# A change to a kernel

A Trainium2 kernel in raw Bass. Each change is traced through the code before it is run; then its result is given, and at the end why.

## The inputs

From the reference program:

~~~python
kernel_name = 'mk_macaron_d1_jaxref_r8_d56d55'
_drawn_inputs = setup_inputs
def setup_inputs(seed: int=0):
    np.random.seed(seed)
    _w = jnp.asarray
    def _L0_attn_setup():
        import jax, jax.numpy as jnp
        import numpy as np
        import math
        N_EMBD = 128
        N_HEAD = 16
        BLOCK_SIZE = 128
        B, T = (4, 128)
        key = jax.random.key(seed)
        ks = jax.random.split(key, 7)
        C = N_EMBD
        return {'x': jax.random.normal(ks[0], (B, T, C), dtype=jnp.float32), 'Wqk': jax.random.normal(ks[1], (C, 2 * C), dtype=jnp.float32) * 0.02, 'bqk': jnp.zeros((2 * C,), dtype=jnp.float32), 'Wgate': jax.random.normal(ks[2], (C, N_HEAD), dtype=jnp.float32) * 0.02, 'bgate': jnp.zeros((N_HEAD,), dtype=jnp.float32), 'Wproj': jax.random.normal(ks[3], (C, C), dtype=jnp.float32) * 0.02, 'bproj': jnp.zeros((C,), dtype=jnp.float32)}
    _L0_attn_in = _L0_attn_setup()
    def _L0_ffn_setup():
        import jax, jax.numpy as jnp
        import numpy as np
        B, T, D, E = (4, 128, 128, 8)
        HD = 4 * D
        key = jax.random.key(seed)
        k1, k2, k3, k4 = jax.random.split(key, 4)
        std = 0.5 * D ** (-0.5)
        bound = 3.0 ** 0.5 * std
        x = jax.random.normal(k1, (B, T, D), dtype=jnp.float32)
        router_w = jax.random.normal(k2, (E, D), dtype=jnp.float32) * 0.02
        expert_fc = jax.random.uniform(k3, (E, D, HD), dtype=jnp.float32, minval=-bound, maxval=bound)
        expert_proj = jax.random.normal(k4, (E, D, HD), dtype=jnp.float32) * 0.02
        return {'x': x, 'router_w': router_w, 'expert_fc': expert_fc, 'expert_proj': expert_proj}
    _L0_ffn_in = _L0_ffn_setup()
    _d = {'L0_attn_x': _L0_attn_in['x'], 'L0_attn_Wqk': _L0_attn_in['Wqk'], 'L0_attn_bqk': _L0_attn_in['bqk'], 'L0_attn_Wgate': _L0_attn_in['Wgate'], 'L0_attn_bgate': _L0_attn_in['bgate'], 'L0_attn_Wproj': _L0_attn_in['Wproj'], 'L0_attn_bproj': _L0_attn_in['bproj'], 'L0_ffn_router_w': _L0_ffn_in['router_w'], 'L0_ffn_expert_fc': _L0_ffn_in['expert_fc'], 'L0_ffn_expert_proj': _L0_ffn_in['expert_proj']}
    _x0 = _d['L0_attn_x']
    _d['L0_attn_x'] = jax.random.normal(jax.random.fold_in(jax.random.key(seed), 1), (8, 512, 128), dtype=_x0.dtype)
    del _x0
    return _d
def setup_inputs(seed=0):
    import zlib
    import numpy as np
    out = dict(_drawn_inputs(seed))
    spreads = {'L0_attn_bqk': (0.0, 0.8), 'L0_attn_bgate': (0.0, 0.8), 'L0_attn_bproj': (0.0, 0.1)}
    factors = {'L0_attn_Wqk': 8.0, 'L0_attn_Wgate': 8.0, 'L0_attn_Wproj': 8.0}
    for name, (base, spread) in spreads.items():
        noise = np.random.default_rng([zlib.crc32(name.encode()), seed]).standard_normal(out[name].shape)
        drawn = base * np.exp(spread * noise) if base else spread * noise
        out[name] = jnp.asarray(drawn.astype(out[name].dtype))
    for name, factor in factors.items():
        out[name] = (out[name] * factor).astype(out[name].dtype)
    return out
~~~

## The kernel

This version passes the check below. Parts that the changes do not touch are left out, as marked.

~~~python
import concourse.bass as bass
from concourse import mybir
from contextlib import ExitStack
B, T, C = 8, 512, 128
N_TILES = B * T // 128
N_HEADS, HEAD = 16, 8
WINDOWS = [max(4, 128 // 2 ** h) for h in range(N_HEADS)]
DENSE = 4
LIGHT = N_HEADS - DENSE
LC = LIGHT * HEAD
SHIFTS = 4
E, HID = 8, 512
KT = HID // 128
SEG = ((slice(0, 12), slice(12, N_TILES)), (slice(0, 20), slice(20, N_TILES)))
SEG_TILES = [[s.stop - s.start for s in segs] for segs in SEG]
MOST = max(max(n) for n in SEG_TILES)
NBS = [[n + E - 1 for n in ns] for ns in SEG_TILES]
BLOCK0 = [(0, n[0]) for n in NBS]
NB = sum(NBS[0])
SCALE = HEAD ** -0.5
EPS = 1e-5
BIG = 1e30
NP = NB // 2
CROSS = [n[0] // 2 for n in NBS]
LQ, DK, LK, GL = 0, LC, LC + DENSE * HEAD, LC + C
QKG = LC + C + N_HEADS
UNITS = 7
RG = 2
GROUPS = N_TILES // RG
LN1 = (slice(0, 6), slice(6, 12), slice(12, 22), slice(22, N_TILES))
LN2 = (slice(0, 12), slice(12, 20), slice(20, N_TILES))
LN_TILES = max(s.stop - s.start for s in (*LN1, *LN2))
OUT_BANK = (2, 6)
ROW = 2 * C + 1
NO_TOKEN = 2.0
PAD = 8
PREV = [min(w, 128) for w in WINDOWS[:DENSE]]
SCORE_AT = []
for h in range(DENSE):
    SCORE_AT.append((h // 2, 0 if h % 2 == 0 else 128 + PREV[h - 1]))
BANK_COLS = [sum(128 + PREV[h] for h in (0, 1)), sum(128 + PREV[h] for h in (2, 3))]
CONST = {"ident": 128, "below": 128, "first_of_ties": E, "block_no": max(max(n) for n in NBS), "full_blocks": MOST,
# ... lines 43 to 47 left out
CONST_COLS = _at
SOON = CONST_AT["mask_first"][0]
def macaron(nc, x_in, w_qkg, b_qkg, w_q4, w_k4, b_q4, b_k4, w_proj, b_proj, w_router, w_fc, w_out, consts, out):
    f32, bf16, i32, u32 = mybir.dt.float32, mybir.dt.bfloat16, mybir.dt.int32, mybir.dt.uint32
    ALU, ACT, AX = mybir.AluOpType, mybir.ActivationFunctionType, mybir.AxisListType
    ds = bass.ds
    ctx = ExitStack()
    with ctx:
        def sb(name, shape, dt=f32):
            return ctx.enter_context(nc.sbuf_tensor(name, shape, dt))
        def sem(name):
            return ctx.enter_context(nc.semaphore(name))
        bank = [ctx.enter_context(nc.psum_tensor(f"bank{i}", [128, 512], f32)) for i in range(8)]
        rows = sb("rows", [128, N_TILES, ROW])
        xn, x, token = rows[:, :, 0:C], rows[:, :, C:2 * C], rows[:, :, 2 * C]
        late = sb("late", [128, N_TILES * C + 2 * DENSE * 256])
        yg = late[:, 0:N_TILES * C].rearrange("p (n c) -> p n c", c=C)
        P = late[:, N_TILES * C:].rearrange("p (u h k) -> p u h k", u=2, h=DENSE)
# ... lines 66 to 69 left out
        rstd = sb("rstd", [128, N_TILES])
# ... lines 71 to 86 left out
        def const(name):
            a, b = CONST_AT[name]
            return cst[:, a:b]
# ... lines 90 to 96 left out
        before = sb("before", [128, E * MOST])
# ... lines 98 to 126 left out
        part = sb("part", [128, SHIFTS, 4, LC])
        part4 = sb("part4", [128, SHIFTS, 4, HEAD])
# ... lines 129 to 133 left out
        osh = sb("osh", [128, 4, LC])
        o4 = sb("o4", [128, 4 * HEAD])
        nmax = sb("nmax", [128, 4, DENSE])
        PT = sb("PT", [128, 2, DENSE, 2, 128])
# ... lines 138 to 147 left out
        rows_d = nc.dram_tensor("rows_d", [NB * 128, C], f32, kind="Internal")
        late_rows_d = nc.dram_tensor("late_rows_d", [NB * 128, ROW], f32, kind="Internal")
        y_d = nc.dram_tensor("y_d", [NB * 128, C], f32, kind="Internal")
        k_d = nc.dram_tensor("k_d", [PAD + B * T, LC], f32, kind="Internal")
# ... lines 152 to 165 left out
        step_s = sem("vector_step")
        xres_s = sem("residual_updated")
        cent_s = sem("rows_centred")
        sq_s = sem("squares_ready")
        var_s = sem("squares_summed")
        rstd_s = sem("spread_known")
        rt_px_s = sem("route_rows_transposed")
        rt_T_s = sem("route_transposes_copied")
        logit_s = sem("logits_ready")
        hot_s = sem("expert_choice_ready")
        rank_s = sem("ranks_ready")
        slot_s = sem("slots_ready")
        scat_s = [sem(f"rows_scattered{n}") for n in range(2)]
# ... lines 179 to 204 left out
        ptc_s = sem("dense_probs_copied")
        pv_s = sem("dense_outputs_ready")
        lprod_s = sem("light_products_ready")
        lsc_s = sem("light_scores_ready")
        lp_s = sem("light_probs_ready")
        lpart_s = sem("light_parts_ready")
        gl_s = sem("gate_logits_ready")
        ge_s = sem("gates_ready")
        gated_s = sem("gated_ready")
        gp_s = sem("gated_transposed")
        gT_s = sem("gated_copied")
        proj_s = sem("projection_ready")
        att_s = sem("attention_added")
        out_s = sem("output_stored")
        FILL = 8
        EARLY_OUT = 12
        LATE = ((0, 8), (8, NBS[1][0]), (NBS[1][0], NB))
        def placed(f, h):
            return sum(SEG_TILES[g][h] for g in range(f + 1))
        def probs_after(i, n):
            return 16 * i + 4 + 2 * n
        def batch(i):
            return slice(4 * i, 4 * i + 4)
        def len_of(tiles):
            return tiles.stop - tiles.start
        def runs(lo, hi, alone):
            cuts = sorted({lo, hi, *(c for a in alone for c in (a, a + 1) if lo <= c <= hi)})
            return list(zip(cuts, cuts[1:]))
        def ahead(i, n, k):
            i, n = i + (n + k) // UNITS, (n + k) % UNITS
            return (i, n) if i < B else None
        def unit(n):
            if n == 0:
                return 0, [(h, h * 128, 128) for h in range(DENSE)]
            t, k = (n + 1) // 2, (n - 1) % 2
            return t, [(h, SCORE_AT[h][1], 128 + PREV[h]) for h in (2 * k, 2 * k + 1)]
        block = ctx.enter_context(nc.Block())
        def normalise_batch(eng, i):
            eng.wait_ge(rstd_s, len(SEG[0]) + 1 + [4 * i < tiles.stop for tiles in LN2].index(True))
            if i:
                eng.wait_ge(a_px_s, i)
            eng.tensor_tensor(xb[:, :, :], xn[:, ds(i * 4, 4), :],
                              rstd[:, ds(i * 4, 4)].unsqueeze(2).to_broadcast([128, 4, C]), ALU.mult).then_inc(xb_s, 1)
        def light_products(eng, i, u):
            lq = qkg[:, u, :, LQ:LQ + LC]
            eng.wait_ge(ks_s[u], (i // 2 + 1) * 32 * SHIFTS)
            if i:
                eng.wait_ge(lsc_s, i)
            eng.tensor_tensor(prod4[:, :, :, :], ks4[:, u, :, :, :],
                              lq[:, :, 0:HEAD].unsqueeze(1).to_broadcast([128, SHIFTS, 4, HEAD]), ALU.mult)
            eng.tensor_tensor(prod[:, :, :, :], ks[:, u, :, :, :],
                              lq.unsqueeze(1).to_broadcast([128, SHIFTS, 4, LC]), ALU.mult).then_inc(lprod_s, 1)
        def light_parts(eng, i, u):
            eng.wait_ge(lp_s, i + 1)
            eng.tensor_tensor(part4[:, :, :, :].rearrange("p s t d -> p (s t) d"),
                              ks4[:, u, :, :, :].rearrange("p s t d -> p (s t) d"),
                              pl4[:, 0:SHIFTS, :, 0].rearrange("p s t -> p (s t)").unsqueeze(2).to_broadcast(
                                  [128, SHIFTS * 4, HEAD]), ALU.mult)
            eng.tensor_tensor(part[:, :, :, :].rearrange("p s t (h d) -> p (s t h) d", d=HEAD),
                              ks[:, u, :, :, :].rearrange("p s t (h d) -> p (s t h) d", d=HEAD),
                              pl4[:, SHIFTS:, :, :].rearrange("p s t h -> p (s t h)").unsqueeze(2).to_broadcast(
                                  [128, SHIFTS * 4 * LIGHT, HEAD]), ALU.mult).then_inc(lpart_s, 1)
        @block.sync
        def _(sp):
            for n, tiles in enumerate(LN1):
                sp.dma_start(x[:, tiles, :], x_v[:, tiles, :]).then_inc(x_in_s[n], 16)
                if n == 0:
                    sp.dma_start(cst[:, 0:SOON], consts[:, 0:SOON]).then_inc(const_s, 16)
                    sp.dma_start(wr[:, :], w_router).then_inc(route_w_s, 16)
# ... lines 274 to 282 left out
            for dst, src in ((wqkg, w_qkg), (wq4, w_q4), (wk4, w_k4), (bq4, b_q4), (bk4, b_k4), (wproj, w_proj)):
                sp.dma_start(dst[:, :], src).then_inc(att_w_s, 16)
            sp.dma_start(bqkg[:, :], b_qkg.to_broadcast([128, QKG])).then_inc(att_w_s, 16)
            sp.dma_start(bproj[:, :], b_proj.to_broadcast([128, C])).then_inc(att_w_s, 16)
            def load(f, j):
                src = late_rows_d[ds(j * 256, 256), 0:C] if f else rows_d[ds(j * 256, 256), :]
                sp.dma_start(xs[:, :, :], src.rearrange("(u p) c -> p u c", p=128)).then_inc(ld_s, 16)
            def load_late(f, k):
                if f:
                    a, b = LATE[k]
                    sp.dma_start(xid[:, a:b, :], late_rows_d[a * 128:b * 128, C:].rearrange("(n p) c -> p n c", p=128)
                                 ).then_inc(xid_s[k], 16)
            def store(f, j, v):
                if f:
                    return
                sp.wait_ge(y_s, 2 * j + v + 1)
                sp.dma_start(y_d[ds(j * 256 + v * 128, 128), :], ys[:, v, :]).then_inc(st_s[v], 16)
            def ffn(f):
                def step(j, first=False, last=False):
                    if not first:
                        store(f, j - 1, 1)
                    if not last:
                        sp.wait_ge(px_s, j + (NP * f + 2))
                        load(f, j + 2)
                    store(f, j, 0)
                sp.wait_ge(scat_s[0], 16 * placed(f, 0))
                load(f, 0)
                load_late(f, 0)
                sp.wait_ge(px_s, NP * f + 1)
                load(f, 1)
                load_late(f, 1)
                step(0, first=True)
                with sp.Fori(1, CROSS[f] - 2) as j:
                    step(j)
                sp.wait_ge(scat_s[1], 16 * placed(f, 1))
                load_late(f, 2)
                with sp.Fori(CROSS[f] - 2, NP - 2) as j:
                    step(j)
                step(NP - 2, last=True)
                step(NP - 1, last=True)
                store(f, NP - 1, 1)
# ... lines 324 to 339 left out
            for i in range(B):
                keys(i, i % 2)
                a, b = i * FILL, min((i + 1) * FILL, NB)
                if a < b:
                    sp.dma_start(late_rows_d[a * 128:b * 128, :].rearrange("(p n) c -> p n c", p=128),
                                 no_token.unsqueeze(1).to_broadcast([128, b - a, ROW])).then_inc(no_token_s, 16)
            ffn(1)
            sp.wait_ge(out_s, 16 * NB)
        @block.gpsimd
        def _(pool):
            pool.memset(yg[:, 0:NP, :], 0.0).then_inc(cleared_s, 1)
            pool.memset(ones[:, :], 1.0).then_inc(cleared_s, 1)
            pool.memset(P[:, :, :, :], 0.0).then_inc(cleared_s, 1)
            pool.memset(sc[:, :, :, :], -BIG).then_inc(cleared_s, 1)
            def scatter(f, h):
                pool.wait_ge(slot_s, 2 * f + h + 1)
                for t in range(SEG[f][h].start, SEG[f][h].stop):
                    pool.indirect_dma_start(
                        out=(late_rows_d if f else rows_d)[:, :],
                        out_offset=bass.IndirectOffsetOnAxis(ap=slot[:, t:t + 1].bitcast(u32), axis=0),
                        in_=rows[:, t, :] if f else xn[:, t, :], in_offset=None).then_inc(scat_s[h], 16)
            def put_out(blocks):
                for b in blocks:
                    pool.wait_ge(y_s, 2 * NP + b + 1)
                    pool.indirect_dma_start(
                        out=out_rows, out_offset=bass.IndirectOffsetOnAxis(ap=xid[:, b, C:C + 1].bitcast(u32), axis=0),
                        in_=xid[:, b, 0:C], in_offset=None, bounds_check=B * T - 1, oob_is_err=False).then_inc(out_s, 16)
            def gather(h):
                for v in range(2):
                    pool.wait_ge(st_s[v], 16 * (CROSS[0] + 1 if h == 0 else NP))
                for t in range(SEG[0][h].start, SEG[0][h].stop):
                    pool.indirect_dma_start(
                        out=yg[:, t, :], out_offset=None, in_=y_d[0:(BLOCK0[0][h] + NBS[0][h]) * 128, :],
                        in_offset=bass.IndirectOffsetOnAxis(ap=slot[:, t:t + 1].bitcast(u32), axis=0)
                    ).then_inc(gath_s[t // 4], 16)
            def squares(n, tiles):
                pool.wait_ge(cent_s, n + 1)
                pool.wait_ge(var_s, n)
                pool.tensor_tensor(sq[:, 0:len_of(tiles), :], xn[:, tiles, :], xn[:, tiles, :], ALU.mult).then_inc(sq_s, 1)
            def add_output_bias(n, tiles):
                pool.wait_ge(att_w_s, 16 * 8)
                pool.wait_ge(cent_s, n + 1)
                pool.tensor_tensor(x[:, tiles, :], x[:, tiles, :],
                                   bproj[:, :].unsqueeze(1).to_broadcast([128, len_of(tiles), C]), ALU.add).then_inc(bias_s, 1)
            def window(i):
                if i > 0:
                    light_products(pool, i, i % 2)
                if i + 2 < B:
                    normalise_batch(pool, i + 2)
                if i == 1:
                    squares(6, LN2[2])
                if i + 1 < B:
                    light_parts(pool, i, i % 2)
                if i == 1:
                    add_output_bias(6, slice(LN2[1].start, N_TILES))
            pool.wait_ge(zero_s, 48)
            scatter(0, 0)
            scatter(0, 1)
# ... lines 398 to 401 left out
            add_output_bias(4, LN2[0])
            for i in range(B):
                window(i)
            pool.wait_ge(no_token_s, 16 * -(-NB // FILL))
            scatter(1, 0)
            put_out(range(0, EARLY_OUT))
            scatter(1, 1)
            put_out(range(EARLY_OUT, NB))
        @block.scalar
        def _(act):
            act.preload_act_table(ACT.Exp)
            def squares(n, tiles, at=0):
                act.wait_ge(cent_s, n + 1)
                if at == 0 and n:
                    act.wait_ge(var_s, n)
                act.activation(sq[:, at:at + len_of(tiles), :], xn[:, tiles, :], ACT.Square).then_inc(sq_s, 1)
            def route_copy(f, g, banks):
                m = GROUPS * f + g
                act.wait_ge(rt_px_s, m + 1)
                if m >= 2:
                    act.wait_ge(logit_s, m - 1)
                act.activation(rT[:, m % 2, :], bank[banks[g % 2]][:, 0:RG * 128], ACT.Copy).then_inc(rt_T_s, 1)
            def copy_rows(f, j, v):
                if v == 0:
                    act.wait_ge(px_s, j + (NP * f + 1))
                act.activation(xT[:, v, :], bank[5][:, v * 128:(v + 1) * 128], ACT.Copy).then_inc(xT_s, 1)
            its_expert = [act.alloc_register(f"expert_of_block{v}") for v in range(2)]
            def load_expert(j, v):
                act.reg_load(its_expert[v], expert[0:1, ds(2 * j + v, 1)])
            def copy_weights(v):
                e = act.snap(its_expert[v], min_val=0, max_val=E - 1)
                act.activation(fcb[:, v, :], fc[:, ds(e, 1), :].rearrange("p e h -> p (e h)"), ACT.Copy)
            def squares_of(f, j, v):
                act.wait_ge(r_s, 2 * j + (2 * NP * f + v + 1))
                block_h = hT[:, v, :, :].rearrange("p k c -> p (k c)")
                act.activation(block_h, block_h, ACT.Square).then_inc(hT_s, 1)
# ... lines 438 to 447 left out
                act.wait_ge(h_s, 2 * j + (2 * NP * f + 2))
                copy_weights(1)
                copy_rows(f, j + 1, 1)
                if left > 1:
                    load_expert(j + 2, 0)
                squares_of(f, j, 1)
            def ffn(f, work):
                for v in range(2):
                    load_expert(0, v)
                    if f and v:
                        act.wait_ge(proj_s, B)
                    copy_weights(v)
                    copy_rows(f, 0, v)
                load_expert(1, 0)
                for lo, hi in runs(0, NP - 2, work):
                    for w in work.get(lo, ()):
                        w()
                    if hi > lo + 1:
                        with act.Fori(lo, hi) as j:
                            ffn_step(f, j)
                    else:
                        ffn_step(f, lo)
                ffn_step(f, NP - 2, left=1)
                ffn_step(f, NP - 1, left=0)
            def copy_batch(i):
                act.wait_ge(a_px_s, i + 1)
                act.activation(xnT[:, i % 2, :], bank[6][:, :], ACT.Copy).then_inc(a_xT_s, 1)
            def copy_queries(i, heads):
                act.wait_ge(q_s, i + 1)
                for h in heads:
                    act.activation(qT[:, i % 2, h, :], bank[7][:, :], ACT.Identity, bias=bq4s[:, h:h + 1],
                                   scale=const("head_scale")[:, h:h + 1]).then_inc(qkT_s, 1)
            def copy_keys(i):
                act.wait_ge(k_s, i + 1)
                act.activation(kT[:, i % 2, :], bank[6][:, :], ACT.Identity, bias=bk4[:, 0:1]).then_inc(qkT_s, 1)
# ... lines 483 to 502 left out
            def light_probs(i):
                act.wait_ge(lsc_s, i + 1)
                act.activation(pl[:, :], scm[:, :], ACT.Exp, scale=SCALE).then_inc(lp_s, 1)
            def gates(i):
                act.wait_ge(gl_s, i + 1)
                act.activation(ge[:, i % 2, :, :], gl[:, :, :], ACT.Exp).then_inc(ge_s, 1)
            def copy_gated(i):
                act.wait_ge(gp_s, i + 1)
                act.activation(gT, bank[6][:, :], ACT.Copy).then_inc(gT_s, 1)
# ... lines 512 to 546 left out
            act.activation(maskb[:, :], cst[:, a:b_], ACT.Copy).then_inc(masks_s, 1)
            act.wait_ge(slot_s, 1)
            act.wait_ge(ffn_w_s, 32)
            ffn(0, {CROSS[0] - 2: [lambda: act.wait_ge(slot_s, 2)]})
            act.wait_ge(att_w_s, 16 * 8)
            act.activation(bq4s[:, :], bq4[:, :], ACT.Copy, scale=SCALE).then_inc(bq_s, 1)
# ... lines 553 to 559 left out
                for n in range(UNITS):
                    slot_of(i, n)
            route_copy(1, 12, (2, 2))
            copy_gated(B - 1)
            route_copy(1, 13, (2, 2))
            act.wait_ge(slot_s, 3)
            ffn(1, {0: [lambda: squares(13, batch(B - 2))],
                    1: [lambda: squares(14, batch(B - 1), at=4), lambda: route_copy(1, 14, (2, 2))],
                    2: [lambda: route_copy(1, 15, (2, 2))],
                    CROSS[1] - 2: [lambda: act.wait_ge(slot_s, 4)]})
        @block.vector
        def _(dve):
            steps = [0]
            def step(ins):
                steps[0] += 1
                ins.then_inc(step_s, 1)
                dve.wait_ge(step_s, steps[0])
            def row_sums(tiles):
                step(nc.vector.tensor_reduce(rowsum[:, tiles], x[:, tiles, :], AX.X, ALU.add))
            def over_c(a, tiles):
                return a[:, tiles].unsqueeze(2).to_broadcast([128, tiles.stop - tiles.start, C])
            def centre(tiles, more=False):
                ins = nc.vector.scalar_tensor_tensor(xn[:, tiles, :], over_c(rowsum, tiles), -1.0 / C,
                                                     x[:, tiles, :], ALU.mult, ALU.add)
                if not more:
                    ins.then_inc(cent_s, 1)
            def sum_squares(n, tiles, at, more=False):
                dve.wait_ge(sq_s, n + 1)
                ins = nc.vector.tensor_reduce(var[:, tiles], sq[:, at:at + len_of(tiles), :], AX.X, ALU.add)
                if not more:
                    ins.then_inc(var_s, 1)
            def variance(n, tiles):
                sum_squares(n, tiles, 0)
            def root_guess(n, tiles):
                dve.wait_ge(var_s, n + 1)
                step(nc.vector.tensor_scalar(var[:, tiles], var[:, tiles], 1.0 / C, EPS, ALU.mult, ALU.add))
                step(nc.vector.tensor_scalar(rstd[:, tiles].bitcast(i32), var[:, tiles].bitcast(i32),
                                             -0.5, float(0x5f3759df), ALU.mult, ALU.add))
            def root_step(tiles, last=False):
                near = newton[:, 0:len_of(tiles)]
                step(nc.vector.tensor_tensor(near, rstd[:, tiles], rstd[:, tiles], ALU.mult))
                step(nc.vector.scalar_tensor_tensor(near, near, -0.5, var[:, tiles], ALU.mult, ALU.mult))
                root = nc.vector.scalar_tensor_tensor(rstd[:, tiles], near, 1.5, rstd[:, tiles], ALU.add, ALU.mult)
                if last:
                    root.then_inc(rstd_s, 1)
                else:
                    step(root)
            def spread(n, tiles):
                root_guess(n, tiles)
                for k in range(3):
                    root_step(tiles, last=k == 2)
            def normalise(f, r, tiles):
                dve.wait_ge(rstd_s, r)
                dve.wait_ge(rt_px_s, GROUPS * f + tiles.stop // RG)
                nc.vector.tensor_tensor(xn[:, tiles, :], xn[:, tiles, :], over_c(rstd, tiles), ALU.mult)
            def choose(f, h, b):
                k = SEG_TILES[f][h]
                logits = bank[b][:, 512 - k * E:].rearrange("p (t e) -> p t e", e=E)
                def along(ap):
                    return ap.unsqueeze(2).to_broadcast([128, k, E])
                dve.wait_ge(logit_s, GROUPS * f + SEG[f][h].stop // RG)
                step(nc.vector.tensor_reduce(top[:, 0:k], logits, AX.X, ALU.max))
                step(nc.vector.tensor_tensor(tied[:, 0:k, :], logits, along(top[:, 0:k]), ALU.is_equal))
                step(nc.vector.tensor_tensor(tied[:, 0:k, :], tied[:, 0:k, :],
                                             const("first_of_ties").unsqueeze(1).to_broadcast([128, k, E]), ALU.mult))
                step(nc.vector.tensor_reduce(top2[:, 0:k], tied[:, 0:k, :], AX.X, ALU.max))
                nc.vector.tensor_tensor(hot[:, 0:k, :], tied[:, 0:k, :], along(top2[:, 0:k]),
                                        ALU.is_equal).then_inc(hot_s, 1)
            def by_expert(a, k):
                return a[:, 0:E * k].rearrange("p (e t) -> p e t", e=E)
            def count_blocks(f, h, b):
                k = SEG_TILES[f][h]
                counts = bank[b][:, k * E:2 * k * E].rearrange("p (t e) -> p e t", e=E)
                dve.wait_ge(rank_s, 2 * f + h + 1)
                step(nc.vector.tensor_copy(by_expert(cnt, k), counts))
                step(nc.vector.tensor_tensor_scan(upto[:, 0:E * k], ones[:, 0:E * k], cnt[:, 0:E * k], 0.0, ALU.mult, ALU.add))
                step(nc.vector.tensor_tensor(before[:, 0:E * k], upto[:, 0:E * k], cnt[:, 0:E * k], ALU.subtract))
                step(nc.vector.tensor_tensor(n_tok[:, :], by_expert(upto, k)[:, :, k - 1], by_expert(before, k)[:, :, 0],
                                             ALU.subtract))
                step(nc.vector.tensor_tensor(by_expert(over, k), n_tok[:, :].unsqueeze(2).to_broadcast([128, E, k]),
                                             const("full_blocks")[:, 0:k].unsqueeze(1).to_broadcast([128, E, k]), ALU.is_gt))
                step(nc.vector.tensor_reduce(n_blk[:, :], by_expert(over, k), AX.X, ALU.add))
                step(nc.vector.tensor_tensor_scan(blk_end[:, :], ones[:, 0:E], n_blk[:, :], 0.0, ALU.mult, ALU.add))
            def place_blocks(f, h):
                k, blocks, b0 = SEG_TILES[f][h], NBS[f][h], BLOCK0[f][h]
                step(nc.vector.tensor_tensor(base[:, :], blk_end[:, :], n_blk[:, :], ALU.subtract))
                step(nc.vector.scalar_tensor_tensor(base[:, :], base[:, :], 128.0, by_expert(before, k)[:, :, 0],
                                                    ALU.mult, ALU.subtract))
                step(nc.vector.tensor_tensor(past[:, 0:blocks, :],
                                             const("block_no")[0:1, 0:blocks].unsqueeze(2).to_broadcast([1, blocks, E]),
                                             blk_end[0:1, :].unsqueeze(1).to_broadcast([1, blocks, E]), ALU.is_ge))
                step(nc.vector.tensor_reduce(expert_f[:, 0:blocks], past[:, 0:blocks, :], AX.X, ALU.add))
                step(nc.vector.tensor_scalar(expert[:, b0:b0 + blocks], expert_f[:, 0:blocks], float(E - 1), None, ALU.min))
            def place_tokens(f, h, b):
                k = SEG_TILES[f][h]
                ranks = bank[b][:, 0:k * E].rearrange("p (t e) -> p t e", e=E)
                step(nc.vector.tensor_tensor(by_expert(place, k), by_expert(before, k),
                                             base[:, :].unsqueeze(2).to_broadcast([128, E, k]), ALU.add))
                step(nc.vector.tensor_tensor(slot_e[:, 0:k, :], by_expert(place, k).rearrange("p e t -> p t e"), ranks,
                                             ALU.add))
                step(nc.vector.tensor_tensor(slot_e[:, 0:k, :], slot_e[:, 0:k, :], hot[:, 0:k, :], ALU.mult))
                step(nc.vector.tensor_reduce(slot_f[:, 0:k], slot_e[:, 0:k, :], AX.X, ALU.add))
                nc.vector.tensor_scalar(slot[:, SEG[f][h]], slot_f[:, 0:k], float(BLOCK0[f][h] * 128), None,
                                        ALU.add).then_inc(slot_s, 1)
            def relu(f, j, v):
                dve.wait_ge(h_s, 2 * j + (2 * NP * f + v + 1))
                nc.vector.tensor_scalar(hT[:, v, :, :].rearrange("p k c -> p (k c)"), bank[v][:, :], 0.0, None,
                                        ALU.max).then_inc(r_s, 1)
# ... lines 668 to 685 left out
            def ffn(f, work):
                for lo, hi in runs(0, NP, {0, 1, *work}):
                    if hi > lo + 1:
                        with dve.Fori(lo, hi) as j:
                            ffn_step(f, j)
                    else:
                        between, after = work.get(lo, ((), ()))
                        ffn_step(f, lo, lo == 0, lo == 1, between)
                        for w in after:
                            w()
                copy_out(f, NP - 1, 1)
            def residual(tiles, n):
                for g in range(tiles.start // 4, tiles.stop // 4):
                    dve.wait_ge(gath_s[g], 64)
                nc.vector.scalar_tensor_tensor(x[:, tiles, :], yg[:, tiles, :], 0.5, x[:, tiles, :],
                                               ALU.mult, ALU.add).then_inc(xres_s, 1)
                dve.wait_ge(xres_s, n)
            def add_bias(i, k):
                dve.wait_ge(qkg_p_s, 2 * i + k + 1)
                nc.vector.tensor_tensor(qkg[:, i % 2, 2 * k:2 * k + 2, :],
                                        bank[5][:, 0:2 * QKG].rearrange("p (t c) -> p t c", t=2),
                                        bqkg[:, :].unsqueeze(1).to_broadcast([128, 2, QKG]), ALU.add).then_inc(qkg_s, 1)
# ... lines 708 to 727 left out
            def light_scores(i):
                scm_s = scm[:, :].rearrange("p (s a) -> p s a", s=8)
                sc_s = sc[:, :, :, :].rearrange("p s t h -> p s (t h)")
                step(nc.vector.tensor_reduce(lmax[:, :], sc_s.rearrange("p s a -> p a s"), AX.X, ALU.max))
                nc.vector.tensor_tensor(scm_s, sc_s, lmax[:, :].unsqueeze(1).to_broadcast([128, 8, 4 * LIGHT]),
                                        ALU.subtract).then_inc(lsc_s, 1)
# ... lines 734 to 738 left out
                step(nc.vector.tensor_reduce(gmax[:, :], g, AX.X, ALU.max))
                nc.vector.tensor_tensor(gl[:, :, :], g, gmax[:, :].unsqueeze(2).to_broadcast([128, 4, N_HEADS]),
                                        ALU.subtract).then_inc(gl_s, 1)
            def over_d(a):
                return a.unsqueeze(a.ndim).to_broadcast(list(a.shape) + [HEAD])
            def light_outputs(i):
                dve.wait_ge(lpart_s, i + 1)
                nc.vector.tensor_reduce(o4[:, :], part4[:, :, :, :].rearrange("p s t d -> p (t d) s"), AX.X, ALU.add)
                nc.vector.tensor_reduce(den[:, i % 2, :, DENSE:], pl4.rearrange("p s t h -> p t h s"), AX.X, ALU.add)
                step(nc.vector.tensor_reduce(osh[:, :, :].rearrange("p t c -> p (t c)"),
                                             part[:, :, :, :].rearrange("p s t c -> p (t c) s"), AX.X, ALU.add))
                step(nc.vector.tensor_tensor(osh[:, :, 0:HEAD], osh[:, :, 0:HEAD],
                                             o4[:, :].rearrange("p (t d) -> p t d", d=HEAD), ALU.add))
            def gate(i):
                u = i % 2
                dve.wait_ge(ge_s, i + 1)
                step(nc.vector.tensor_reduce(gsum[:, :], ge[:, u, :, :], AX.X, ALU.add))
                dve.wait_ge(p_s, probs_after(i, UNITS - 1))
                step(nc.vector.tensor_tensor(dg[:, :, :], den[:, u, :, :],
                                             gsum[:, :].unsqueeze(2).to_broadcast([128, 4, N_HEADS]), ALU.mult))
                step(nc.vector.reciprocal(rc[:, :, :], dg[:, :, :]))
                step(nc.vector.tensor_tensor(fac[:, :, :], ge[:, u, :, :], rc[:, :, :], ALU.mult))
                if i:
                    dve.wait_ge(gp_s, i)
                nc.vector.tensor_tensor(gated[:, :, DENSE * HEAD:].rearrange("p t (h d) -> p t h d", d=HEAD),
                                        osh[:, :, :].rearrange("p t (h d) -> p t h d", d=HEAD),
                                        over_d(fac[:, :, DENSE:]), ALU.mult)
                dve.wait_ge(pv_s, 4 * i + 4)
                nc.vector.tensor_tensor(gated[:, :, 0:DENSE * HEAD].rearrange("p t (h d) -> p t h d", d=HEAD),
                                        bank[4][:, 0:4 * DENSE * HEAD].rearrange("p (t h d) -> p t h d", t=4, d=HEAD),
                                        over_d(fac[:, :, 0:DENSE]), ALU.mult).then_inc(gated_s, 1)
            def attended(i):
                dve.wait_ge(proj_s, i + 1)
                dve.wait_ge(bias_s, 1 if i < LN2[0].stop // 4 else 2)
                nc.vector.tensor_tensor(x[:, ds(i * 4, 4), :], bank[7][:, :].rearrange("p (t c) -> p t c", t=4),
                                        x[:, ds(i * 4, 4), :], ALU.add).then_inc(att_s, 1)
            def half_attended(i):
                dve.wait_ge(att_s, i)
# ... lines 777 to 788 left out
            def slot_of(i, n):
# ... lines 790 to 812 left out
                    light_scores(i)
                if i >= 2:
                    if n == 2:
                        variance(7 + i - 2, batch(i - 2))
                    if n == 5 and i + 1 < B:
                        spread(7 + i - 2, batch(i - 2))
                    if n == 6 and i + 1 < B:
                        normalise(1, len(SEG[0]) + len(LN2) + 1 + i - 2, batch(i - 2))
                if (i, n) in besides:
                    besides[i, n]()
            dve.wait_ge(const_s, 16)
            dve.wait_ge(cleared_s, 4)
            dve.wait_ge(x_in_s[0], 16)
            row_sums(LN1[0])
# ... lines 827 to 834 left out
            sum_squares(1, LN1[1], LN1[0].stop)
            spread(1, SEG[0][0])
            choose(0, 0, 4)
            dve.wait_ge(x_in_s[3], 16)
            row_sums(LN1[3])
            centre(LN1[3])
            normalise(0, 1, SEG[0][0])
            count_blocks(0, 0, 4)
            place_blocks(0, 0)
            place_tokens(0, 0, 4)
            variance(2, LN1[2])
            variance(3, LN1[3])
            spread(3, SEG[0][1])
            choose(0, 1, 3)
            normalise(0, 2, SEG[0][1])
            count_blocks(0, 1, 3)
            place_blocks(0, 1)
            place_tokens(0, 1, 3)
            def add_early(i):
                return lambda: residual(batch(i), i + 1)
            def sum_early(i):
                return lambda: row_sums(batch(i))
            def centre_early(i):
                return lambda: centre(batch(i), more=i < 2)
            def squares_early(i):
                return lambda: sum_squares(4, batch(i), 4 * i, more=i < 2)
            def root_early(last=False):
                return lambda: root_step(LN2[0], last)
            ffn(0, {NP - 8: ([add_early(0)], [add_early(1)]),
# ... lines 864 to 890 left out
            row_sums(batch(B - 1))
            centre(batch(B - 1))
            def late_loaded(k):
                return lambda: dve.wait_ge(xid_s[k], 16)
            def root_late(last_step=False):
                return lambda: root_step(last, last_step)
            ffn(1, {0: ([late_loaded(0)], [lambda: sum_squares(13, batch(B - 2), 0)]),
                    1: ((), [lambda: sum_squares(14, batch(B - 1), 4)]),
                    2: ([lambda: root_guess(14, last)], [root_late()]),
                    3: ([root_late()], [lambda: choose(1, 1, 2)]),
                    LATE[1][0] // 2: ([root_late(True), late_loaded(1)], [lambda: normalise(1, len(SEG[0]) + len(LN2) + B - 2, last)]),
                    5: ((), [lambda: count_blocks(1, 1, 2)]),
                    6: ([lambda: place_blocks(1, 1)], [lambda: place_tokens(1, 1, 2)]),
                    CROSS[1]: ([late_loaded(2)], ())})
        @block.tensor
        def _(pe):
            def route_turn(f, g, banks):
                m = GROUPS * f + g
                if f == 0:
                    pe.wait_ge(cent_s, 1 + [RG * g < tiles.stop for tiles in LN1].index(True))
                else:
                    pe.wait_ge(cent_s, len(LN1) + len(LN2) + 1 + RG * g // 4)
                if f == 1 and RG * g == SEG[1][1].start:
                    pe.wait_ge(slot_s, 3)
                if m > 1:
                    pe.wait_ge(rt_T_s, m - (banks[0] != banks[1]))
                for k in range(RG):
                    mm = pe.transpose(bank[banks[g % 2]][:, k * 128:(k + 1) * 128], xn[:, RG * g + k, :], ident)
                mm.then_inc(rt_px_s, 1)
            def route_logits(f, g, b):
                m = GROUPS * f + g
                tiles = SEG[f][RG * g >= SEG[f][1].start]
                pe.wait_ge(rt_T_s, m + 1)
                for k in range(RG):
                    at = 512 - (tiles.stop - RG * g - k) * E
                    mm = pe.matmul(bank[b][:, at:at + E], rT[:, m % 2, k * 128:(k + 1) * 128], wr[:, :],
                                   start=True, stop=True)
                mm.then_inc(logit_s, 1)
            def rank(f, h, b):
                pe.wait_ge(hot_s, 2 * f + h + 1)
                cols = SEG_TILES[f][h] * E
                choice = hot[:, 0:SEG_TILES[f][h], :].rearrange("p t e -> p (t e)")
                pe.matmul(bank[b][:, 0:cols], const("below"), choice, start=True, stop=True)
                pe.matmul(bank[b][:, cols:2 * cols], ones[:, 0:128], choice, start=True, stop=True).then_inc(rank_s, 1)
            def turn_rows(f, j):
                pe.wait_ge(ld_s, (j + (NP * f + 1)) * 16)
                for v in range(2):
                    mm = pe.transpose(bank[5][:, v * 128:(v + 1) * 128], xs[:, v, :], ident)
                mm.then_inc(px_s, 1)
# ... lines 940 to 963 left out
            def ffn(f, work):
                pe.wait_ge(ffn_w_s, 32)
                turn_rows(f, 0)
                ffn_step(f, 0, first=True)
                for lo, hi in runs(1, NP - 1, work):
                    for w in work.get(lo, ()):
                        w()
                    if hi > lo + 1:
                        with pe.Fori(lo, hi) as j:
                            ffn_step(f, j)
                    else:
                        ffn_step(f, lo)
                for w in work.get(NP - 1, ()):
                    w()
                ffn_step(f, NP - 1, last=True)
                second_products(f, NP - 1, 1)
# ... lines 980 to 986 left out
            def dense_queries(i):
                pe.wait_ge(a_xT_s, i + 1)
                if i >= 3:
                    pe.wait_ge(att_s, i - 2)
                pe.matmul(bank[7][:, :], wq4[:, :], xnT[:, i % 2, :], start=True, stop=True).then_inc(q_s, 1)
            def dense_keys(i):
                pe.matmul(bank[6][:, :], wk4[:, :], xnT[:, i % 2, :], start=True, stop=True).then_inc(k_s, 1)
# ... lines 994 to 1042 left out
            def turn_gated(i):
                pe.wait_ge(gated_s, i + 1)
                pe.wait_ge(qkT_s, (DENSE + 1) * min(i + 3, B))
                for t in range(4):
                    mm = pe.transpose(bank[6][:, t * 128:(t + 1) * 128], gated[:, t, :], ident)
                mm.then_inc(gp_s, 1)
            def project(i):
                pe.wait_ge(gT_s, i + 1)
                for t in range(4):
                    mm = pe.matmul(bank[7][:, t * 128:(t + 1) * 128], gT[:, t * 128:(t + 1) * 128], wproj[:, :],
                                   start=True, stop=True)
                mm.then_inc(proj_s, 1)
# ... lines 1055 to 1117 left out
            route_logits(1, 12, 2)
            route_turn(1, 13, (2, 2))
            project(B - 1)
            route_logits(1, 13, 2)
            def last_added():
                pe.wait_ge(att_s, B)
            ffn(1, {1: [last_added, lambda: route_turn(1, 14, (2, 2))],
                    2: [lambda: route_logits(1, 14, 2), lambda: route_turn(1, 15, (2, 2))],
                    3: [lambda: route_logits(1, 15, 2)],
                    5: [lambda: rank(1, 1, 2)]})
def kernel(**inputs):
    import numpy as np
    import concourse.bacc as bacc
    from concourse import mybir as mb
    from concourse.bass_utils import run_bass_kernel_spmd as run
    a = {k.split("_", 1)[1]: np.ascontiguousarray(v) for k, v in inputs.items()}
    wqk, bqk = a["attn_Wqk"], a["attn_bqk"]
    def spread_heads(w):
        z = np.zeros((w.shape[0], 32 - HEAD), w.dtype)
        return np.concatenate([p for h in range(DENSE) for p in (w[:, h * HEAD:(h + 1) * HEAD], z)], axis=1)
    p = np.arange(128)
    key = np.arange(-128, 128)
    lag = p[:, None] - key[None, :]
    off = [np.where((lag >= 0) & (lag < w), 0.0, -BIG) for w in WINDOWS[:DENSE]]
    o = np.arange(7, -1, -1)
    light = np.where(p[:, None, None] < o[None, :, None], -BIG, np.zeros((128, 8, LIGHT)))
    consts = {
        "ident": np.eye(128), "below": np.triu(np.ones((128, 128)), 1),
        "mask_first": np.concatenate([m[:, 128:] for m in off], axis=1),
        "mask_rest": np.concatenate([m[:, 128 - v:] for m, v in zip(off, PREV)], axis=1),
        "light_mask": light.reshape(128, -1),
        "first_of_ties": np.tile(np.arange(E, 0, -1), (128, 1)),
        "block_no": np.tile(np.arange(max(max(n) for n in NBS)), (128, 1)),
        "full_blocks": np.tile(128 * np.arange(MOST), (128, 1)),
        "token": p[:, None] + 128 * np.arange(N_TILES)[None, :],
        "head_scale": SCALE * (p[:, None] // 32 == np.arange(DENSE)[None, :]),
    }
    consts = np.concatenate([consts[n] for n in CONST], axis=1).astype(np.float32)
    no_bias = np.zeros(HEAD, bqk.dtype)
    b_q4 = np.concatenate([spread_heads(np.concatenate([bqk[h * HEAD:(h + 1) * HEAD] if g == h else no_bias
                                                        for g in range(DENSE)])[None, :]).reshape(128, 1)
                           for h in range(DENSE)], axis=1)
    arrays = {
        "x": a["attn_x"],
        "w_qkg": np.concatenate([wqk[:, DENSE * HEAD:], a["attn_Wgate"]], axis=1),
        "b_qkg": np.concatenate([bqk[DENSE * HEAD:], a["attn_bgate"]])[None, :],
        "w_q4": spread_heads(wqk[:, :C]), "w_k4": spread_heads(wqk[:, C:]),
        "b_q4": b_q4, "b_k4": spread_heads(bqk[None, C:]).reshape(128, 1),
        "w_proj": a["attn_Wproj"], "b_proj": a["attn_bproj"][None, :],
        "w_router": a["ffn_router_w"].T, "w_fc": a["ffn_expert_fc"],
        "w_out": a["ffn_expert_proj"].transpose(0, 2, 1), "consts": consts,
    }
    arrays = {k: np.ascontiguousarray(v) for k, v in arrays.items()}
    nc = bacc.Bacc("TRN2", target_bir_lowering=False, num_devices=1)
    args = [nc.dram_tensor(f"in_{n}", v.shape, mb.dt.from_np(v.dtype), kind="ExternalInput").ap() for n, v in arrays.items()]
    out = nc.dram_tensor("out_rows", (B, T, C), mb.dt.float32, kind="ExternalOutput").ap()
    macaron(nc, *args, out)
    r = run(nc, [{f"in_{n}": v for n, v in arrays.items()}], core_ids=[0])
    return r.results[0]["out_rows"]
~~~

## The check

Each version is built for the chip and then run in the instruction-level simulator with its race detector on. The run must end, and the outputs must be finite and agree with the reference within bounds. A version can fail by a data race, a semaphore race, a deadlock, NaN or inf, wrong values, a read of memory that it has not written, or a refusal by the build. The simulator fills memory that was never written with NaN and refuses most reads of bytes that still belong to an earlier tile. The race detector takes semaphore waits and drains, with what follows from them, as order. Queue order serves between TensorE's matmuls and transposes, except in the row-tile case below; on another engine it does not order a compute instruction's write after an earlier compute instruction's read, whatever the distance. It also counts as data races, when nothing orders them, two engines on one PSUM bank and 32-partition quadrant, reads included; two matmuls from different row tiles of one tiling mode into one bank and quadrant; and two Pool instructions in which different Q7 cores both read or both write the same 16 partitions, the cores being counted from each operand's start partition. A wait on an engine's compute instruction covers its earlier compute instructions. Most reads of SBUF or PSUM bytes last written under another tensor's name are refused, padding included.

## Change 1, to the kernel above

~~~diff
--- before.py
+++ after.py
@@ -169,6 +169,7 @@
         sq_s = sem("squares_ready")
         var_s = sem("squares_summed")
         rstd_s = sem("spread_known")
+        norm_s = sem("rows_normalised")
         rt_px_s = sem("route_rows_transposed")
         rt_T_s = sem("route_transposes_copied")
         logit_s = sem("logits_ready")
@@ -208,6 +209,7 @@
         lsc_s = sem("light_scores_ready")
         lp_s = sem("light_probs_ready")
         lpart_s = sem("light_parts_ready")
+        losh_s = sem("light_outputs_summed")
         gl_s = sem("gate_logits_ready")
         ge_s = sem("gates_ready")
         gated_s = sem("gated_ready")
@@ -217,7 +219,7 @@
         att_s = sem("attention_added")
         out_s = sem("output_stored")
         FILL = 8
-        EARLY_OUT = 12
+        EARLY_OUT = 6
         LATE = ((0, 8), (8, NBS[1][0]), (NBS[1][0], NB))
         def placed(f, h):
             return sum(SEG_TILES[g][h] for g in range(f + 1))
@@ -264,6 +266,17 @@
                               ks[:, u, :, :, :].rearrange("p s t (h d) -> p (s t h) d", d=HEAD),
                               pl4[:, SHIFTS:, :, :].rearrange("p s t h -> p (s t h)").unsqueeze(2).to_broadcast(
                                   [128, SHIFTS * 4 * LIGHT, HEAD]), ALU.mult).then_inc(lpart_s, 1)
+            eng.wait_ge(lpart_s, 2 * i + 1)
+            eng.tensor_tensor(part[:, 0:2, :, :], part[:, 0:2, :, :], part[:, 2:4, :, :], ALU.add).then_inc(lpart_s, 1)
+            eng.wait_ge(lpart_s, 2 * i + 2)
+            if i:
+                eng.wait_ge(gated_s, i)
+            eng.tensor_tensor(osh[:, :, :], part[:, 0, :, :], part[:, 1, :, :], ALU.add).then_inc(losh_s, 1)
+        def normalise(eng, f, r, tiles):
+            eng.wait_ge(rstd_s, r)
+            eng.wait_ge(rt_px_s, GROUPS * f + tiles.stop // RG)
+            eng.tensor_tensor(xn[:, tiles, :], xn[:, tiles, :],
+                              rstd[:, tiles].unsqueeze(2).to_broadcast([128, len_of(tiles), C]), ALU.mult).then_inc(norm_s, 1)
         @block.sync
         def _(sp):
             for n, tiles in enumerate(LN1):
@@ -352,6 +365,7 @@
             pool.memset(P[:, :, :, :], 0.0).then_inc(cleared_s, 1)
             pool.memset(sc[:, :, :, :], -BIG).then_inc(cleared_s, 1)
             def scatter(f, h):
+                pool.wait_ge(norm_s, 2 + SEG[1][0].stop // 4 + h if f else h + 1)
                 pool.wait_ge(slot_s, 2 * f + h + 1)
                 for t in range(SEG[f][h].start, SEG[f][h].stop):
                     pool.indirect_dma_start(
@@ -388,6 +402,8 @@
                     normalise_batch(pool, i + 2)
                 if i == 1:
                     squares(6, LN2[2])
+                if i >= 3:
+                    normalise(pool, 1, len(SEG[0]) + len(LN2) + 1 + i - 3, batch(i - 3))
                 if i + 1 < B:
                     light_parts(pool, i, i % 2)
                 if i == 1:
@@ -405,6 +421,7 @@
             pool.wait_ge(no_token_s, 16 * -(-NB // FILL))
             scatter(1, 0)
             put_out(range(0, EARLY_OUT))
+            normalise(pool, 1, len(SEG[0]) + len(LN2) + 1 + SEG[1][0].stop // 4, SEG[1][1])
             scatter(1, 1)
             put_out(range(EARLY_OUT, NB))
         @block.scalar
@@ -451,14 +468,17 @@
                 if left > 1:
                     load_expert(j + 2, 0)
                 squares_of(f, j, 1)
-            def ffn(f, work):
+            def ffn(f, work, before=()):
                 for v in range(2):
                     load_expert(0, v)
                     if f and v:
                         act.wait_ge(proj_s, B)
                     copy_weights(v)
+                load_expert(1, 0)
+                for w in before:
+                    w()
+                for v in range(2):
                     copy_rows(f, 0, v)
-                load_expert(1, 0)
                 for lo, hi in runs(0, NP - 2, work):
                     for w in work.get(lo, ()):
                         w()
@@ -563,10 +583,9 @@
             copy_gated(B - 1)
             route_copy(1, 13, (2, 2))
             act.wait_ge(slot_s, 3)
-            ffn(1, {0: [lambda: squares(13, batch(B - 2))],
-                    1: [lambda: squares(14, batch(B - 1), at=4), lambda: route_copy(1, 14, (2, 2))],
-                    2: [lambda: route_copy(1, 15, (2, 2))],
-                    CROSS[1] - 2: [lambda: act.wait_ge(slot_s, 4)]})
+            ffn(1, {0: [lambda: squares(13, batch(B - 2)), lambda: squares(14, batch(B - 1), at=4)],
+                    CROSS[1] - 2: [lambda: act.wait_ge(slot_s, 4)]},
+                before=[lambda: route_copy(1, 14, (2, 4)), lambda: route_copy(1, 15, (2, 4))])
         @block.vector
         def _(dve):
             steps = [0]
@@ -608,10 +627,6 @@
                 root_guess(n, tiles)
                 for k in range(3):
                     root_step(tiles, last=k == 2)
-            def normalise(f, r, tiles):
-                dve.wait_ge(rstd_s, r)
-                dve.wait_ge(rt_px_s, GROUPS * f + tiles.stop // RG)
-                nc.vector.tensor_tensor(xn[:, tiles, :], xn[:, tiles, :], over_c(rstd, tiles), ALU.mult)
             def choose(f, h, b):
                 k = SEG_TILES[f][h]
                 logits = bank[b][:, 512 - k * E:].rearrange("p (t e) -> p t e", e=E)
@@ -742,11 +757,9 @@
             def over_d(a):
                 return a.unsqueeze(a.ndim).to_broadcast(list(a.shape) + [HEAD])
             def light_outputs(i):
-                dve.wait_ge(lpart_s, i + 1)
-                nc.vector.tensor_reduce(o4[:, :], part4[:, :, :, :].rearrange("p s t d -> p (t d) s"), AX.X, ALU.add)
+                dve.wait_ge(losh_s, i + 1)
+                step(nc.vector.tensor_reduce(o4[:, :], part4[:, :, :, :].rearrange("p s t d -> p (t d) s"), AX.X, ALU.add))
                 nc.vector.tensor_reduce(den[:, i % 2, :, DENSE:], pl4.rearrange("p s t h -> p t h s"), AX.X, ALU.add)
-                step(nc.vector.tensor_reduce(osh[:, :, :].rearrange("p t c -> p (t c)"),
-                                             part[:, :, :, :].rearrange("p s t c -> p (t c) s"), AX.X, ALU.add))
                 step(nc.vector.tensor_tensor(osh[:, :, 0:HEAD], osh[:, :, 0:HEAD],
                                              o4[:, :].rearrange("p (t d) -> p t d", d=HEAD), ALU.add))
             def gate(i):
@@ -816,8 +829,6 @@
                         variance(7 + i - 2, batch(i - 2))
                     if n == 5 and i + 1 < B:
                         spread(7 + i - 2, batch(i - 2))
-                    if n == 6 and i + 1 < B:
-                        normalise(1, len(SEG[0]) + len(LN2) + 1 + i - 2, batch(i - 2))
                 if (i, n) in besides:
                     besides[i, n]()
             dve.wait_ge(const_s, 16)
@@ -838,7 +849,7 @@
             dve.wait_ge(x_in_s[3], 16)
             row_sums(LN1[3])
             centre(LN1[3])
-            normalise(0, 1, SEG[0][0])
+            normalise(nc.vector, 0, 1, SEG[0][0])
             count_blocks(0, 0, 4)
             place_blocks(0, 0)
             place_tokens(0, 0, 4)
@@ -846,7 +857,7 @@
             variance(3, LN1[3])
             spread(3, SEG[0][1])
             choose(0, 1, 3)
-            normalise(0, 2, SEG[0][1])
+            normalise(nc.vector, 0, 2, SEG[0][1])
             count_blocks(0, 1, 3)
             place_blocks(0, 1)
             place_tokens(0, 1, 3)
@@ -894,13 +905,12 @@
                 return lambda: dve.wait_ge(xid_s[k], 16)
             def root_late(last_step=False):
                 return lambda: root_step(last, last_step)
+            choose(1, 1, 2)
             ffn(1, {0: ([late_loaded(0)], [lambda: sum_squares(13, batch(B - 2), 0)]),
-                    1: ((), [lambda: sum_squares(14, batch(B - 1), 4)]),
-                    2: ([lambda: root_guess(14, last)], [root_late()]),
-                    3: ([root_late()], [lambda: choose(1, 1, 2)]),
-                    LATE[1][0] // 2: ([root_late(True), late_loaded(1)], [lambda: normalise(1, len(SEG[0]) + len(LN2) + B - 2, last)]),
-                    5: ((), [lambda: count_blocks(1, 1, 2)]),
-                    6: ([lambda: place_blocks(1, 1)], [lambda: place_tokens(1, 1, 2)]),
+                    1: ([lambda: sum_squares(14, batch(B - 1), 4)], [lambda: root_guess(14, last), root_late()]),
+                    2: ([root_late()], [root_late(True)]),
+                    3: ([lambda: count_blocks(1, 1, 2)], [lambda: place_blocks(1, 1)]),
+                    LATE[1][0] // 2: ([late_loaded(1), lambda: place_tokens(1, 1, 2)], ()),
                     CROSS[1]: ([late_loaded(2)], ())})
         @block.tensor
         def _(pe):
@@ -1121,10 +1131,12 @@
             route_logits(1, 13, 2)
             def last_added():
                 pe.wait_ge(att_s, B)
-            ffn(1, {1: [last_added, lambda: route_turn(1, 14, (2, 2))],
-                    2: [lambda: route_logits(1, 14, 2), lambda: route_turn(1, 15, (2, 2))],
-                    3: [lambda: route_logits(1, 15, 2)],
-                    5: [lambda: rank(1, 1, 2)]})
+            for g in (14, 15):
+                route_turn(1, g, (2, 4))
+            for g in (14, 15):
+                route_logits(1, g, 2)
+            last_added()
+            ffn(1, {1: [lambda: rank(1, 1, 2)]})
 def kernel(**inputs):
     import numpy as np
     import concourse.bacc as bacc
~~~

### Trace

1. Hunks in order.
 - New semaphores `norm_s` and `losh_s`; `EARLY_OUT` goes from 12 to 6.
 - `light_parts` gains two adds over `part` and `osh`, and `lpart_s` now counts two per batch. A shared `normalise(eng, ...)` increments `norm_s`.
 - Pool: `scatter` waits on `norm_s`; `window(i)` normalises batch i-3 for i>=3; a last `normalise` stands before `scatter(1, 1)`.
 - - ACT: `ffn` gets `before` and copies both weights before the rows; route copies 14 and 15 use banks (2, 4) ahead of the rows; squares 14 moves to step 0, where squares 13 already stood.
 - DVE: its own `normalise` is removed, `light_outputs` loses the reduction into `osh`, `choose(1, 1, 2)` moves before `ffn(1)`, and the work table is rearranged.
 - PE: turns 14 and 15 use banks (2, 4), then logits, then `last_added`; rank moves to step 1.

2. `lpart_s`. Batch 0: the part product brings it to 1, `wait_ge(lpart_s, 1)`, the first add brings it to 2, `wait_ge(lpart_s, 2)`. Batch 3 starts at 6 and waits for 7 and 8. Batch 7 starts at 14 and waits for 15 and 16. A wait on the second product also covers `part4`. The in-place add reads shifts 0 to 3 and writes 0 and 1 after the first wait, and the second add follows the second wait. The sum is still over all four shifts. Closed by the two waits.

3. Could the next `light_parts` overwrite `part` while the second add reads it? It waits on `lp_s >= i+1`, which follows `lsc_s >= i+1`, so DVE has issued `light_scores(i)`. DVE's `light_outputs(i-1)` waits `losh_s >= i`. The order holds if `light_outputs(i-1)` precedes `light_scores(i)`. That placement is in `slot_of`, left out in part. The untouched `part4` read needs the same placement, so the new read adds no condition of its own.

4. `osh`: Pool writes batch i after `wait_ge(gated_s, i)`, whose increment follows both products of `gate(i-1)`, so the old readers are done. DVE reads after `losh_s >= i+1`. The o4 reduction is now stepped before `osh[:, :, 0:HEAD]` is updated; the den reduction is covered by the following step. A cycle would need DVE to hold `gate(i-1)` behind Pool's osh add of batch i. Where the last `light_parts` stands is left out, since the printed Pool window skips i=7.

5. Other waits on `lpart_s`: the printed old consumer, `light_outputs`, now uses `losh_s`. `keys` must not reload `ks[u]` before `light_parts(i-2)` ends. Its waits are left out in part; a wait still written in single counts would be too weak by itself. No printed line decides this, and it stays as residual risk.

6. Pool `normalise` indices. In window 3 the batch is 0 and r = 2+3+1+0 = 6. DVE's `spread` of batch 0 at slot (2, 5) is increment 6 of `rstd_s`. In window 7 the batch is 4 and r = 10, given at (6, 5). The last call has r = 6+5 = 11, given by `root_late(True)`. The `rt_px_s` waits are 18 for batch 0 and 32 for the last. PE readers of `xn` are covered by `rt_px_s`; the square readers are covered through sum, var and rstd.

7. `norm_s`: DVE gives 2, windows 3 to 7 give 5, the last call gives 1. `scatter(0, h)` waits 1 and 2; `scatter(1, 0)` waits 2+5 = 7; `scatter(1, 1)` waits 8. Pool increments only after `scatter(0, 1)`, so no wait can be met by the wrong increment. All operands are SBUF, legal for Pool. The Trainium skill page on GPSIMD says consecutive Pool instructions are no barrier between cores; here each core stays on its own partitions and the DMAs wait on `norm_s`.

8. Did removing DVE's normalise drop a needed wait? The last root of a spread increments `rstd_s`, not `step_s`, and reads `newton`. The next spread writes `newton` only after stepped guesses, whose waits cover earlier DVE instructions. Closed by `step`.

9. PE turns 14 and 15. Turn 14 (m=30) waits only `rt_T_s >= 29`, while group 13 (m=29) also used bank 2. Could the transpose overwrite a bank being copied? `route_logits(1, 13, 2)`, just before, waited `rt_T_s >= 30`, so copy 13 is done. Turn 15 writes bank 4 columns 0 to 255. The printed last reader there is `gate(7)`, and `turn_gated(7)` waited `gated_s >= 8`. Closed.

10. Copies and logits. Copy 14 waits `logit_s >= 29` before rewriting `rT` slot 0; copy 15 waits 30 for slot 1. Logits 14 write bank 2 after `rt_T_s >= 31`, while copy 15 reads bank 4, so no two engines meet in a bank. Logit columns for tiles 28 to 31 begin at 480, clear of the transposes.

11. Cycle check. DVE centres batch 7, giving `cent_s` 15, before `choose(1, 1, 2)` waits `logit_s >= 32`. From DVE, PE turns 14 and 15 wait only for that centre. ACT reaches the copies after `slot_s >= 3` and `proj_s >= 8`, both given earlier. `last_added` waits for `attended(7)`, also earlier than `choose`. No cycle in the printed order.

12. ACT `ffn`: `load_expert(1, 0)` still follows `copy_weights(0)`, and each `xT_s` increment still follows its weights. Squares 13 wait `var_s >= 13`; squares 14 use sq slots 4 to 7 after that wait. `sq_s` 14 and 15 match the sums at steps 0 and 1.

13. DVE table: guess, two ordinary root steps and the last one make three. Rank on PE at step 1 waits `hot_s >= 4`, given by `choose`; its start=True matmuls into bank 2 come after DVE read the logits. `count_blocks` at step 3 waits `rank_s >= 4`, then blocks, then tokens at step 4. `before` and `base` have no other printed writer between. `hot` of segment 0 was already consumed, since PE waited `slot_s >= 3`.

14. `put_out(range(0, 6))` needs blocks 0 to 5 only, within the first late load of 0 to 7. DVE does not wait on these stores. SP needs the second scatter only at step 11, after DVE's step 4.

15. Forecast: every printed count closes. The riskiest new access is Pool's write of `osh`, closed by `wait_ge(gated_s, i)`. What remains is any unseen use of `lpart_s` in `keys` and the placement of the last `light_parts`. A pass is the likelier result.

Verdict before the run: it passes the check (chance of passing: 72 in 100).

### Result

The version passed the check.

## Why change 1 passed

A near version failed with a data race:

~~~text
RaceCondition: Single-core race (core 0)
READ(rows) without proper synchronization with prior op WRITE(rows) which is Pool instruction #131, but this READ is only synchronized with Pool instructions through #128. The current op is SDMA packets on SWDGE queue 0 (qPoolDynamic) engines 0,1,2,3,4,5,6,7,8,9,10,11,12,13,14,15 (#80 on engine 0).
Prior Instruction I-661 :  PL TensorTensor wait:S[route_rows_transposed]>=26 out=[dt.float32@rows_set+4112:[[8224, 128], [257, 4], [1, 128]]] in=[dt.float32@rows_set+4112:[[8224, 128], [257, 4], [1, 128]], dt.float32@rstd_set+16:[[32, 128], [1, 4], [0, 128]]] op=AluOpType.mult 
[cut]
~~~

From that version to this one:

~~~diff
--- before.py
+++ after.py
@@ -170,4 +170,5 @@
         var_s = sem("squares_summed")
         rstd_s = sem("spread_known")
+        norm_s = sem("rows_normalised")
         rt_px_s = sem("route_rows_transposed")
         rt_T_s = sem("route_transposes_copied")
@@ -276,5 +277,5 @@
             eng.wait_ge(rt_px_s, GROUPS * f + tiles.stop // RG)
             eng.tensor_tensor(xn[:, tiles, :], xn[:, tiles, :],
-                              rstd[:, tiles].unsqueeze(2).to_broadcast([128, len_of(tiles), C]), ALU.mult)
+                              rstd[:, tiles].unsqueeze(2).to_broadcast([128, len_of(tiles), C]), ALU.mult).then_inc(norm_s, 1)
         @block.sync
         def _(sp):
@@ -365,4 +366,5 @@
             pool.memset(sc[:, :, :, :], -BIG).then_inc(cleared_s, 1)
             def scatter(f, h):
+                pool.wait_ge(norm_s, 2 + SEG[1][0].stop // 4 + h if f else h + 1)
                 pool.wait_ge(slot_s, 2 * f + h + 1)
                 for t in range(SEG[f][h].start, SEG[f][h].stop):
~~~

The easiest place to break is the scatter's read of `rows`. The second-layer normalisation now runs on Pool, and the scatter is a DMA issued from the same Pool queue. By the message, that place in the queue does not make the earlier write complete: the DMA's read was synchronised with Pool only through #128, while the write was #131.

The blamed write waits for `route_rows_transposed` >= 26 and starts at offset 4112 = 16 x 257. That is tiles 16 to 19, batch 4, normalised in window 7. `scatter(1, 0)` reads tiles 0 to 19 of `rows`. The near version let it go on `slot_s` and the `no_token_s` wait, and by the message these left that Pool write uncovered.

Here `normalise` ends in `.then_inc(norm_s, 1)`, and `scatter` waits for `2 + SEG[1][0].stop // 4 + h`. DVE gives 2, windows 3 to 7 give 5 and the last call gives 1, so `scatter(1, 0)` waits for 7 and `scatter(1, 1)` for 8. In the kernel before the change DVE did the normalising itself. For the last tiles the printed table puts it ahead of `place_tokens(1, 1)`, so waiting on `slot_s` covered the write; the call `place_tokens(1, 0)` is in left-out lines, but that version passed. The DMA page of the Trainium skill says the like of two dependent DMAs: sharing a queue is no substitute for a wait on the first one's completion semaphore.

On a chip. No chip run of this version is shown, and a pass in the simulator leaves that open.

The trace in hindsight. The forecast was right. Step 7 decided it: its waits of 1, 2, 7 and 8 on `norm_s` recount correctly, and it says the DMAs wait on that semaphore. It does not spell out that Pool's queue alone leaves the read open, and step 15 ranks the `osh` write as riskier, though the near run broke at the scatter. Steps 3, 4 and 5 rested in part on left-out lines: the place of `light_outputs` and `light_scores` in `slot_of`, the last `light_parts`, and the waits in `keys`. The pass shows no failure from these under the check; how the unseen lines count `lpart_s` remains unprinted.

To carry over. When a compute step moves onto the engine that issues the DMA reading its result, check that this engine, before the DMA, waits on that step or on a later compute instruction of its own (directly, or through an increment that another engine makes after such a wait), or drains, since the old wait on another engine's later increment may no longer cover it.
